# A change to a kernel

A Trainium2 kernel in raw Bass. Each change is traced through the code before it is run; then its result is given, and at the end why.

## The inputs

From the reference program:

~~~python
kernel_name = 'mk_adaln_d2_jaxref_r8_f9ac0c'
~~~

The reference program's inputs, by name, type and shape:

~~~text
L0_attn_J: float32 [4, 1024, 128]
L0_attn_W_Q: float32 [128, 128]
L0_attn_W_K: float32 [128, 128]
L0_attn_gamma: float32 [128]
L0_attn_beta: float32 [128]
L0_ffn_gate_w: float32 [8, 128]
L0_ffn_gate_b: float32 [8]
L0_ffn_w1: float32 [8, 128, 512]
L0_ffn_b1: float32 [8, 512]
L0_ffn_w2: float32 [8, 512, 128]
L0_ffn_b2: float32 [8, 128]
L0_c: float32 [4, 128]
L0_wmod: float32 [128, 768]
L1_attn_W_emb: float32 [2048, 128]
L1_attn_W_anchor: float32 [64, 64]
L1_attn_W_out: float32 [128, 1024]
L1_attn_b_out: float32 [128]
L1_ffn_w1_w: float32 [512, 128]
L1_ffn_w1_s: float32 [512]
L1_ffn_w2_w: float32 [512, 128]
L1_ffn_w2_s: float32 [512]
L1_ffn_h1_w: float32 [512, 512]
L1_ffn_h1_s: float32 [512]
L1_ffn_h2_w: float32 [512, 512]
L1_ffn_h2_s: float32 [512]
L1_ffn_w3_w: float32 [128, 512]
L1_ffn_w3_s: float32 [128]
L1_c: float32 [4, 128]
L1_wmod: float32 [128, 768]
~~~

## The kernel

This version passes the check below. Parts that the changes do not touch are left out, as marked.

~~~python
from contextlib import ExitStack
import concourse.bass as bass
from concourse import mybir
ALU = mybir.AluOpType
ACT = mybir.ActivationFunctionType
F32 = mybir.dt.float32
F32R = mybir.dt.float32r
I32 = mybir.dt.int32
U32 = mybir.dt.uint32
X = mybir.AxisListType.X
B, N, D = 4, 1024, 128
T = N // 128
G, GT = 2, 4
GW = GT * 128
E, HC = 8, 4
# ... lines 16 to 21 left out
NT = (B * N * TOP_K + E * (GW - 1)) // GW
DUMMY = E * REGION
NCOL = 9
C1A0, SA0, C1B0, SB0, GA1, GABO, C1B1, SB1, GBS3 = range(NCOL)
NROW = 5
R_GG, R_GBETA, R_GB0, R_C1A1, R_SA1 = range(NROW)
# ... lines 28 to 31 left out
    def __init__(self, sem, jobs, by=1):
        self.sem, self.jobs, self.by = sem, list(jobs), by
        self.at = {job: i for i, job in enumerate(self.jobs)}
# ... lines 35 to 41 left out
    def raise_(self, job):
        assert self.jobs[self.raised % len(self.jobs)] == job, (job, self.jobs[self.raised % len(self.jobs)])
        self.raised += 1
        return self.sem, self.by
class Once:
    def __init__(self, sem, jobs):
        self.sem, self.jobs = sem, list(jobs)
        self.at = {job: i for i, job in enumerate(self.jobs)}
        self.raised = 0
    def done(self, job):
        return self.sem, self.at[job] + 1
    def raise_(self, job):
        assert self.jobs[self.raised] == job, (job, self.jobs[self.raised])
        self.raised += 1
        return self.sem, 1
def build(nc, ins, out):
    ctx = ExitStack()
    with ctx:
        def sb(name, shape, dt=F32):
            return ctx.enter_context(nc.sbuf_tensor(name, shape, dt))
        def sem(name):
            return ctx.enter_context(nc.semaphore(name))
        def f(ap):
            return ap.bitcast(F32)
        xa = sb("xa", [128, B, T, 128])
# ... lines 67 to 73 left out
        rows = sb("rows", [128, B, NROW, 128])
        modt = sb("modt", [128, B, NCOL])
        ident = sb("ident", [128, 128])
        wwt = sb("wwt", [128, 128])
        ltri = sb("ltri", [128, 128], F32R)
        ones_r = sb("ones_r", [128, 128], F32R)
# ... lines 80 to 83 left out
        gateb = sb("gateb", [128, E])
        fs = sb("fs", [128, 4 * HC + 1])
        neghalf = sb("neghalf", [128, T])
        jv = sb("jv", [128, 32])
        order = sb("order", [128, E])
        erow = sb("erow", [128, E])
# ... lines 90 to 102 left out
        rest = sb("rest", [128, 4])
        flag = sb("flag", [1, 1])
        flag_i = sb("flag_i", [1, 1], I32)
        bout = sb("bout", [128, 1])
        stats = sb("stats", [128, T, 6])
        LNS = ("L0a", "L0i", "L0b", "L1a", "L1b")
        mv = {k: sb(f"mv_{k}", [128, T, 2]) for k in LNS}
        ve = {k: sb(f"ve_{k}", [128, T]) for k in LNS}
        rs = {k: sb(f"rs_{k}", [128, 2, T]) for k in LNS}
# ... lines 112 to 118 stand in the diff
        eq = sb("eq", [128, T, E])
        best = sb("best", [128, 4, T])
        chosen = sb("chosen", [128, B, TOP_K, T, E])
        place = sb("place", [128, TOP_K, T, E])
        rank = sb("rank", [128, T, E])
        posf = sb("posf", [128, B, TOP_K, T])
        sel = sb("sel", [128, T, E], F32R)
        tot = sb("tot", [128, E], F32R)
# ... lines 127 to 136 left out
        def at(name, kb, shape, dt=F32):
            return nc.alloc_sbuf_tensor_at(name, shape, dt, offset=arena_at + kb * 1024)
# ... lines 139 to 151 left out
        ones_f = at("ones_f", 53, [128, 128])
        zeros = at("zeros", 54, [128, GT, 128])
# ... lines 154 to 160 stand in the diff
        wm = at("wm", 80, [128, 2, 768])
        mod = at("mod", 88, [128, 2, 6, 128])
# ... lines 163 to 173 left out
        mcnt = at("mcnt", 76, [128, E])
# ... lines 175 to 184 left out
        ps = ctx.enter_context(nc.psum_tensor("ps", [128, 8, 512], F32))
# ... lines 186 to 189 left out
        gs2, ts, cs, bs, tiles_ = range(G), range(T), range(HC), range(B), range(NT)
        bgs = [(b, g) for b in bs for g in gs2]
        l_mod, l_mod1, l_ln, l_small, l_rows, l_scr, l_ffn, l_emb, l_dummy, l_pad = (sem(n) for n in
            ("mod_loaded", "mod1_loaded", "gamma_beta_loaded", "small_loaded", "rows_loaded", "rows_written",
             "ffn_loaded", "emb_loaded", "dummy_written", "pads_written"))
        l_x = [sem(f"x_loaded{b}") for b in bs]
        l_w = [sem(f"w_loaded{q}") for q in range(4)]
        w_stored = [sem(f"w_stored{q}") for q in range(4)]
        scattered = [sem(f"scattered{b}") for b in bs]
        u_pool, u_silu = sem("consts_made"), sem("silu_made")
        pe_setup = Once(sem("pe_setup"), ["raw0", "raw1", "ww", "cols", "iota"])
        dve_setup = Once(sem("dve_setup"), ["mod", "rows", "modt", "wwt", "consts", "jv"])
        w_hi, w_lo = Once(sem("w_hi"), range(4)), [sem(f"w_lo{q}") for q in range(4)]
        f_hi, f_lo = Once(sem("f_hi"), range(4)), sem("f_lo")
# ... lines 204 to 210 stand in the diff
        act_h0T, act_h0 = Once(sem("act_h0T"), bgs), Once(sem("act_h0"), bgs)
        act_h1T, act_h1 = Once(sem("act_h1T"), bgs), Once(sem("act_h1"), bgs)
        act_gs, act_th = Once(sem("act_gs"), bs), Once(sem("act_th"), bs)
# ... lines 214 to 222 stand in the diff
        jcs = [(j, c) for j in tiles_ for c in cs]
# ... lines 224 to 226 left out
        mp_x, mp_f, mp_s, mp_y = (Once(sem(n), o) for n, o in
                                  (("mp_x", tiles_), ("mp_f", jcs), ("mp_s", tiles_), ("mp_y", tiles_)))
        ma_hi, ma_gelu, ma_y = (Once(sem(n), o) for n, o in (("ma_hi", tiles_), ("ma_gelu", jcs), ("ma_y", tiles_)))
        md_lo, md_split, md_y = (Once(sem(n), o) for n, o in (("md_lo", tiles_), ("md_split", jcs), ("md_y", tiles_)))
        def loaded(sems, j):
            return sems[j % len(sems)], 16 * (j // len(sems) + 1)
        out_stored = [[sem(f"out_stored{i}{g}") for g in gs2] for i in range(2)]
        gathered = [sem(f"gathered{g}") for g in gs2]
# ... lines 235 to 262 left out
        for k in ("L1a", "L1b"):
            for n, d in (("dve_var", var), ("dve_norm", norm), ("pool_rs", root)):
                ev = Events(sem(f"{n}_{k}"), gs2)
# ... lines 266 to 278 left out
        dve_rest, pe_rest, dve_flag = sem("dve_rest"), sem("pe_rest"), sem("dve_flag")
        dve_prod = Events(sem("dve_prod"), [(g, c) for g in gs2 for c in cs])
        pool_mul = Events(sem("pool_mul"), gs2)
        pool_h = Events(sem("pool_h"), gs2)
        pool_asum = Events(sem("pool_asum"), range(1, T))
        every = [v for v in list(locals().values()) if isinstance(v, Events)]
        every = [v for i, v in enumerate(every) if v not in every[:i] and v not in ln_events] + ln_events
        sets = {(0, "ab"): 0, (0, "h1"): 1, (0, "h2"): 0, (1, "ab"): 1, (1, "h1"): 0, (1, "h2"): 1}
# ... lines 287 to 292 stand in the diff
        def over_tiles(row, b, n):
            return rows[:, b, row, :].unsqueeze(1).broadcast_to([128, n, 128])
        block = ctx.enter_context(nc.Block())
        def by_tile(ap):
            return ap.rearrange("(p t) d -> p t d", t=T)
        @block.sync
        def _(sp):
            def load(dst, src, s):
                sp.dma_start(dst, src).then_inc(s, 16)
            for ev in every:
                sp.sem_inc(ev.sem, ev.credit())
# ... lines 304 to 308 left out
            load(gb_rows[0:B, 1, :], ins["beta"].partition_broadcast(B), l_ln)
            for dst, src in [(wkq[:, 0, :], ins["W_K"]), (wkq[:, 1, :], ins["W_Q"]), (gatew[:, :], ins["gate_w"]),
# ... lines 311 to 323 stand in the diff
            sp.wait_ge(l_scr, 16)
            load(rows[:, :, :, :].rearrange("p b r d -> p (b r d)"),
# ... lines 326 to 347 left out
            def weights(j):
                sp.reg_load(which, expert[0:1, j:j + 1])
                load(f(wbuf[:, j % 3]).rearrange("p w s n -> p (w s n)"),
                     wsplit[bass.ds(sp.snap(which), 1)].rearrange("o p n -> p (o n)"), m_w[j % 3])
# ... lines 352 to 387 left out
        def _(pool):
            gp = nc.gpsimd
# ... lines 390 to 393 left out
            gp.memset(oh_f[:, :], 0.0).then_inc(u_pool, 1)
# ... lines 395 to 403 left out
                pool.wait_ge(u_pool, 8 if base == 0 else 9)
            gp.memset(zeros[:, :, :], 0.0).then_inc(u_pool, 1)
            def rstd(k, b):
# ... lines 407 to 412 stand in the diff
                for t in part:
# ... lines 414 to 435 stand in the diff
                for t in range(g * GT, (g + 1) * GT):
# ... lines 437 to 440 left out
            def rstd1(k, g, b):
                pool.wait_ge(*var[k].now(g, b))
                gp.tensor_tensor(rs[k][:, 0, g * GT:(g + 1) * GT], ve[k][:, g * GT:(g + 1) * GT], neghalf[:, 0:GT],
                                 ALU.pow).then_inc(*root[k].raise_(g))
# ... lines 445 to 483 left out
        def _(act):
            sc = nc.scalar
# ... lines 486 to 489 left out
            def from_psum(bank, dst, ev, job, func=ACT.Copy, **kw):
                sc.activation(dst, ps[:, bank, :], func, **kw).then_inc(*ev.raise_(job))
            def expert_hi(q):
                act.wait_ge(l_w[q], 32)
                if q >= 2:
                    act.wait_ge(w_stored[q - 2], 16)
                copy(parts[q % 2][:, :, :, :, :].rearrange("p e w s n -> p w e s n")[:, :, :, 0, :], raw[q % 2][:, :, :, :])\
                    .then_inc(*w_hi.raise_(q))
            def normalize(k, src, dst, b, ev):
                act.wait_ge(*dve_nmr[k].done(b))
                for t in ts:
                    last = sc.activation(dst[:, t, :], src[:, t, :], ACT.Identity, scale=rs[k][:, b % 2, t:t + 1],
                                         bias=nmr[k][:, b % 2, t:t + 1])
                    if t % GT == GT - 1:
                        last.then_inc(*ev.raise_((b, t // GT)))
            def z_made(b):
                if b >= 2:
                    act.wait_ge(*pe_zT.done((b - 2, 1)))
                normalize("L0a", xa[:, b], z[:, b % 2], b, act_z)
            def zb_made(b):
                if b >= 2:
                    act.wait_ge(*pe_zbT.done((b - 2, 1)))
                normalize("L0b", xa[:, b], zb[:, b % 2], b, act_zb)
# ... lines 513 to 525 stand in the diff
                    act.wait_ge(*pe_P.done(b - 1))
                copy(gs[:, :], ps[:, 1, 0:128]).then_inc(*act_gs.raise_(b))
            def h1T_out(b, g):
                act.wait_ge(*pe_zbT.done((b, g)))
# ... lines 530 to 541 stand in the diff
                    act.wait_ge(*dve_w.done(b - 1))
                sc.activation(th[:, :], gap[:, :], ACT.Tanh, scale=0.5).then_inc(*act_th.raise_(b))
            act.wait_ge(l_mod, 32)
# ... lines 545 to 575 stand in the diff
            act.wait_ge(u_emb, 1)
            copy(a_raw[:, :], ps[:, 2:4, :].rearrange("p a n -> p (a n)"), scale=DH ** -0.5).then_inc(u_anch, 1)
            act.wait_ge(u_anch, 1)
            copy(anch[:, 0, :], a_raw[:, :]).then_inc(u_anch_hi, 1)
            act.wait_ge(u_emb, 2)
            for i, k in enumerate((4, 0)):
                copy(vout[:, i * 1024:(i + 1) * 1024], ps[:, k:k + 2, :].rearrange("p a n -> p (a n)")).then_inc(u_vout, 1)
            def x_hi(j):
                act.wait_ge(*mp_x.done(j))
                if j >= 2:
                    act.wait_ge(*mp_f.done((j - 2, HC - 1)))
                from_psum(0, hT[:, j % 2, 0, :], ma_hi, j)
            def gelu(j, c):
# ... lines 589 to 591 left out
                bias = b1sel[:, j, c:c + 1]
# ... lines 593 to 632 left out
            def hidden(g, part, b, midway=None):
# ... lines 634 to 638 left out
                for c in cs:
                    m = 2 * c if part == "ab" else {"h1": 8, "h2": 12}[part] + c
                    act.wait_ge(*pe_ffn.now((g, "a" if part == "ab" else part, c), b))
                    if part == "ab":
# ... lines 643 to 646 left out
                        sc.activation(ring[:, 2 * (c % 2), :], ps[:, 2 + m % 4, :], ACT.Silu,
                                      scale=fs[:, c:c + 1]).then_inc(*act_ffn.raise_((g, part, c)))
# ... lines 649 to 727 left out
        def _(dve):
# ... lines 729 to 732 left out
            def settle(own, ins_):
                chain = chains[own]
                chain[1] += 1
                ins_.then_inc(chain[0], 1)
                dve.wait_ge(chain[0], chain[1])
# ... lines 738 to 740 left out
            def norm_stats(own, k, at_, srcs):
                n = len(srcs)
                for i, s in enumerate(srcs):
                    last = v.bn_stats(stats[:, i, :], s)
                settle_alone(own, last)
                for i in range(n):
                    last = v.bn_aggr(mv[k][:, at_ + i, :], stats[:, i, :])
                settle(own, last)
                return v.tensor_scalar(ve[k][:, at_:at_ + n], mv[k][:, at_:at_ + n, 1], EPS, None, ALU.add)
            def split(own, dst_hi, dst_lo, src, ev, job):
                settle(own, v.tensor_copy(dst_hi, src))
                v.tensor_tensor(dst_lo, src, f(dst_hi), ALU.subtract).then_inc(*ev.raise_(job))
            def over_e(ap):
                return ap.unsqueeze(2).broadcast_to([128, T, E])
            def over_t(ap):
                return ap.unsqueeze(1).broadcast_to([128, T, E])
            def over_j(ap, n=E):
                return ap.unsqueeze(1).broadcast_to([128, NT, n])
            def first_stats(b):
                dve.wait_ge(l_x[b], 16)
                norm_stats("rows", "L0a", 0, [xa[:, b, t, :] for t in ts]).then_inc(*dve_var["L0a"].raise_(b))
            def minus_mean(k, b):
                dve.wait_ge(*pool_rs[k].done(b))
                v.scalar_tensor_tensor(nmr[k][:, b % 2, :], mv[k][:, :, 0], -1.0, rs[k][:, b % 2, :], ALU.mult, ALU.mult)\
                    .then_inc(*dve_nmr[k].raise_(b))
# ... lines 766 to 805 stand in the diff
                for k, src in enumerate((gt, g2)):
                    settle(own, v.tensor_tensor(eq[:, :, :], src[:, :, :], over_e(best[:, 2 * k, :]), ALU.is_equal))
# ... lines 808 to 816 left out
                v.tensor_tensor(sel[:, :, :], chosen[:, b, 0], chosen[:, b, 1], ALU.add).then_inc(*dve_sel.raise_(b))
                dve.wait_ge(*dve_sel.done(b))
            def totals(b):
                settle("rows", v.tensor_reduce(tsum[:, :], f(sel[:, :, :]).rearrange("p t e -> p e t"), X, ALU.add))
                dve.wait_ge(*pe_rank.done(b))
                v.tensor_tensor(tot[:, :], f(tot[:, :]), tsum[:, :], ALU.add).then_inc(*dve_tot.raise_(b))
            def weights(b):
                dve.wait_ge(*act_th.done(b))
                v.tensor_scalar(wgt[:, b, 0, :], th[:, :], 0.5, 0.5, ALU.mult, ALU.add)
                v.tensor_scalar(wgt[:, b, 1, :], th[:, :], -0.5, 0.5, ALU.mult, ALU.add).then_inc(*dve_w.raise_(b))
# ... lines 827 to 833 stand in the diff
                                            rank[:, :, :].unsqueeze(1).broadcast_to([128, TOP_K, T, E]), ALU.mult))
                settle(own, v.tensor_reduce(posf[:, b], place[:, :, :, :], X, ALU.add))
                v.tensor_copy(pos[:, b], posf[:, b]).then_inc(*dve_pos.raise_(b))
# ... lines 837 to 843 stand in the diff
                settle(own, v.tensor_reduce(mten[:, 0, 0:E], mcmp[:, :, :], X, ALU.add))
# ... lines 845 to 880 left out
            def remainders(q, i):
                dve.wait_ge(*w_hi.done(q))
                v.tensor_tensor(parts[q % 2][:, :, i, 1, :], raw[q % 2][:, i], f(parts[q % 2][:, :, i, 0, :]),
                                ALU.subtract).then_inc(w_lo[q], 1)
# ... lines 885 to 904 left out
            r_ = all_rows[0:B]
# ... lines 906 to 909 left out
            v.tensor_copy(r_[:, R_SA1, :], mod[0:B, 1, 0, :]).then_inc(*dve_setup.raise_("rows"))
# ... lines 911 to 916 left out
            v.tensor_scalar(modt[:, :, GBS3], pt[:, :, 7], fs[:, 4 * HC:4 * HC + 1], None, ALU.mult).then_inc(*dve_setup.raise_("modt"))
# ... lines 918 to 921 left out
            v.tensor_copy(ones_r[:, :], ones_f[:, :]).then_inc(*dve_setup.raise_("consts"))
# ... lines 923 to 928 left out
            v.tensor_scalar(tot[:, :], jv[:, 0:E], 0.0, None, ALU.mult)
            v.tensor_tensor(upto[:, :, :], jv[:, 0:E].unsqueeze(1).broadcast_to([128, E, E]),
# ... lines 931 to 965 stand in the diff
                w, at_, n = L1_PARTS[i]
                dve.wait_ge(*f_hi.done(i))
                v.tensor_tensor(w[:, 1, :], ffn_raw[:, at_:at_ + n], f(w[:, 0, :]), ALU.subtract).then_inc(f_lo, 1)
# ... lines 969 to 972 left out
            for i in range(4):
                last = v.tensor_reduce(rest[:, i:i + 1], f(L1_PARTS[i][0][:, 1, :]), X, ALU.max, apply_absolute_value=True)
            settle("rows", last)
            v.tensor_reduce(rest[:, 0:1], rest[:, :], X, ALU.max).then_inc(dve_rest, 1)
            dve.wait_ge(pe_rest, 1)
            settle("rows", v.tensor_reduce(flag[:, :], ps[0:1, 7, 0:128], X, ALU.max))
            settle("rows", v.tensor_scalar(flag[:, :], flag[:, :], 0.0, None, ALU.is_gt))
            v.tensor_copy(flag_i[:, :], flag[:, :]).then_inc(dve_flag, 1)
            def x_lo(j):
                dve.wait_ge(*ma_hi.done(j))
# ... lines 983 to 1025 left out
            def normalized(k, g, b):
                dve.wait_ge(*root[k].now(g, b))
                for i in range(GT):
                    t = g * GT + i
                    dst = hn[:, t, :] if k == "L1a" else misc[:, g, i * 128:(i + 1) * 128]
# ... lines 1031 to 1110 left out
            for b in bs:
# ... lines 1112 to 1132 left out
                for j in range(4):
                    dve.wait_ge(*pe_fin.now(("C", j), b))
                    src = ps[:, 2 + j, :].rearrange("p (k n) -> p k n", k=2)
# ... lines 1136 to 1165 left out
        def _(pe):
            te = nc.tensor
            def transposes(bank, srcs, rows_=128):
                for i, s in enumerate(srcs):
                    last_ = te.transpose(ps[0:rows_, bank, i * 128:(i + 1) * 128], s, ident[:, :])
                return last_
# ... lines 1172 to 1177 left out
            def tiles(x, g):
                return [x[:, t, :] for t in range(g * GT, (g + 1) * GT)]
            def quarters(x):
# ... lines 1181 to 1228 stand in the diff
            def ranks(b):
# ... lines 1230 to 1236 stand in the diff
                    last = te.matmul(r_[:, (t + 1) * E:], ones_r[:, :],
                                     sel[:, t, :].unsqueeze(1).broadcast_to([128, n, E]),
                                     start=False, stop=False, skip_group_check=True)
                last = te.matmul(r_, ones_r[:, :], tot[:, :].unsqueeze(1).broadcast_to([128, T, E]),
                                 start=False, stop=True)
                last.then_inc(*pe_rank.raise_(b))
# ... lines 1243 to 1251 left out
            te.matmul(ps[:, 4, 0:128], wkq[:, 0, :], wkq[:, 1, :], start=True, stop=True).then_inc(*pe_setup.raise_("ww"))
            pe.wait_ge(u_pool, 7)
            pe.wait_ge(*dve_setup.done("mod"))
            for j, (l, at_) in enumerate([(0, 1), (0, 0), (0, 4), (0, 3), (1, 2), (1, 4), (1, 3), (1, 5)]):
                last = te.transpose(ps[:, 1, j * B:(j + 1) * B], mod[0:B, l, at_, :], ident[0:B, 0:B])
            last.then_inc(*pe_setup.raise_("cols"))
# ... lines 1258 to 1294 stand in the diff
                last = te.matmul(ps[:, 2 + h // 8, (h % 8) * A:(h % 8 + 1) * A],
                                 w_emb[0:64, h * 128:(h + 1) * 128], w_oa[0:64, 0, 0:A], start=True, stop=True)
            last.then_inc(u_emb, 1)
            for h in range(H):
                last = te.matmul(ps[:, (4, 5, 0, 1)[h // 4], (h % 4) * 128:(h % 4 + 1) * 128],
                                 w_emb[64:128, h * 128:(h + 1) * 128], w_oa[64:128, h, :], start=True, stop=True)
            last.then_inc(u_emb, 1)
            pe.wait_ge(dve_rest, 1)
            te.transpose(ps[0:1, 7, 0:128], rest[:, 0:1], ident[:, :]).then_inc(pe_rest, 1)
            pe.wait_ge(dve_flag, 1)
            pe.nop(nofuse=True)
            inexact = pe.alloc_register("inexact")
            pe.reg_load(inexact, flag_i[0:1, 0:1])
            def x_transposed(j):
# ... lines 1309 to 1311 left out
                transposes(0, [xs[:, j % 3, i, :] for i in range(GT)]).then_inc(*mp_x.raise_(j))
# ... lines 1313 to 1555 left out
~~~

## The check

Each version is built for the chip and then run in the instruction-level simulator with its race detector on. The run must end, and the outputs must be finite and agree with the reference within bounds. A version can fail by a data race, a semaphore race, a deadlock, NaN or inf, wrong values, a read of memory that it has not written, or a refusal by the build. The simulator fills memory that was never written with NaN and refuses most reads of bytes that still belong to an earlier tile.

## Change 1, to the kernel above

~~~diff
--- before.py
+++ after.py
@@ -112,7 +112,6 @@
         nmr = {k: sb(f"nmr_{k}", [128, 2, T]) for k in ("L0a", "L0b")}
         silu = sb("silu", [128, 8])
         gs = sb("gs", [128, 128])
-        pm = sb("pm", [128, 128])
         pmean = sb("pmean", [128, 1])
         gt = sb("gt", [128, T, E])
         g2 = sb("g2", [128, T, E])
@@ -154,7 +153,8 @@
         z = at("z", 56, [128, 2, T, 128])
         h0T = at("h0T", 64, [128, 2, G, GW])
         h0 = at("h0", 72, [128, T, 128])
-        pcat = at("pcat", 76, [128, 2, 256])
+        pm = at("pm", 76, [128, 2, 128])
+        pcat = at("pcat", 77, [128, 2, 128])
         zb = at("zb", 80, [128, 2, T, 128])
         h1T = at("h1T", 88, [128, 2, G, GW])
         h1 = at("h1", 96, [128, 2, T, 128])
@@ -204,7 +204,7 @@
         u_emb, u_anch, u_anch_hi, u_vout = (sem(n) for n in ("emb_made", "anch_made", "anch_hi", "vout_made"))
         pe_zT, pe_h0 = Once(sem("pe_zT"), bgs), Once(sem("pe_h0"), bgs)
         pe_gram, pe_P = Once(sem("pe_gram"), bs), Once(sem("pe_P"), bs)
-        pe_jn = Once(sem("pe_jn"), [(b, u) for b in bs for u in range(4)])
+        pe_raw, pe_jn = Once(sem("pe_raw"), bgs), Once(sem("pe_jn"), bgs)
         pe_zbT, pe_h1 = Once(sem("pe_zbT"), bgs), Once(sem("pe_h1"), bgs)
         pe_gate, pe_rank, pe_cnt = Once(sem("pe_gate"), bs), Once(sem("pe_rank"), bs), sem("pe_cnt")
         act_z, act_zb = Once(sem("act_z"), bgs), Once(sem("act_zb"), bgs)
@@ -214,9 +214,9 @@
         dve_var = {k: Once(sem(f"dve_var_{k}"), bs) for k in ("L0a", "L0i", "L0b")}
         dve_nmr = {k: Once(sem(f"dve_nmr_{k}"), bs) for k in ("L0a", "L0b")}
         pool_rs = {k: Once(sem(f"pool_rs_{k}"), bs) for k in ("L0a", "L0i", "L0b")}
-        dve_beta = Once(sem("dve_beta"), bs)
-        dve_pcat = Once(sem("dve_pcat"), bs)
-        dve_x1 = Once(sem("dve_x1"), [(b, u) for b in bs for u in range(4)])
+        pool_beta = Once(sem("pool_beta"), bs)
+        dve_pm, dve_pcat = Once(sem("dve_pm"), bs), Once(sem("dve_pcat"), bs)
+        dve_x1 = Once(sem("dve_x1"), bgs)
         dve_gt, dve_gap, dve_sel, dve_w = (Once(sem(n), bs) for n in ("dve_gt", "dve_gap", "dve_sel", "dve_w"))
         dve_rank, dve_pos = Once(sem("dve_rank"), bs), Once(sem("dve_pos"), bs)
         dve_tot, dve_meta, dve_ypos = Once(sem("dve_tot"), bs), sem("dve_meta"), sem("dve_ypos")
@@ -287,6 +287,7 @@
         set_free = {(0, "ab"): (pe_fin, ("O", 1)), (0, "h1"): (pe_fin, ("O", 1)),
                     (0, "h2"): (pe_ffn, (0, "h1", 3)), (1, "ab"): (pe_ffn, (0, "h2", 3)),
                     (1, "h1"): (pe_ffn, (0, "y")), (1, "h2"): (pe_ffn, (1, "h1", 3))}
+        ZB = (0, 6)
         L1_PARTS = [(fab, 0, 1024), (fh1, 1024, 2048), (fh2, 3072, 2048), (fy, 5120, 512)]
         def col(j, b):
             return modt[:, b, j:j + 1]
@@ -311,13 +312,12 @@
                              (bout[:, :], ins["b_out"]), (fs[:, :], ins["scales"]), (b1[:, :], ins["b1"]),
                              (b2[:, :], ins["b2"]), (gateb[:, :], ins["gate_b"].partition_broadcast(128))]:
                 load(dst, src, l_small)
-            load(xa[:, 1], by_tile(ins["x"][1]), l_x[1])
+            for b in range(1, B):
+                load(xa[:, b], by_tile(ins["x"][b]), l_x[b])
             def expert_weights(q):
                 for i, w in enumerate(("w1", "w2")):
                     load(raw[q % 2][:, i].rearrange("p e n -> p (e n)"), ins[w][:, q * 1024:(q + 1) * 1024], l_w[q])
             expert_weights(0)
-            for b in range(2, B):
-                load(xa[:, b], by_tile(ins["x"][b]), l_x[b])
             sp.wait_ge(*dve_setup.done("rows"))
             load(scratch.rearrange("b (r d) -> b r d", r=NROW), all_rows[0:B], l_scr)
             expert_weights(1)
@@ -407,6 +407,10 @@
                 pool.wait_ge(*dve_var[k].done(b))
                 gp.tensor_tensor(rs[k][:, b % 2, :], ve[k][:, :], neghalf[:, :], ALU.pow)\
                     .then_inc(*pool_rs[k].raise_(b))
+            def beta(b):
+                pool.wait_ge(*act_z.done((b, 1)))
+                pool.wait_ge(l_rows, 16)
+                gp.tensor_tensor(xa[:, b], xa[:, b], over_tiles(R_GBETA, b, T), ALU.add).then_inc(*pool_beta.raise_(b))
             def scatter(b, part):
                 pool.wait_ge(*act_h1.done((b, 1)))
                 pool.wait_ge(*dve_pos.done(b))
@@ -414,22 +418,24 @@
                     for k in range(TOP_K):
                         gp.indirect_dma_start(disp, bass.IndirectOffsetOnAxis(pos[:, b, k, t:t + 1].bitcast(U32), 0),
                                               h1[:, b % 2, t, :], None).then_inc(scattered[b], 16)
-            rstd("L0a", 0)
-            for r in range(B + 3):
-                if 0 <= r - 3:
-                    scatter(r - 3, range(3, 5))
-                if 0 <= r - 1 < B:
-                    rstd("L0i", r - 1)
-                if 0 <= r - 3:
-                    scatter(r - 3, range(5, 7))
-                if r + 1 < B:
-                    rstd("L0a", r + 1)
-                if 0 <= r - 3:
-                    scatter(r - 3, range(7, T))
-                if 0 <= r - 1 < B:
-                    rstd("L0b", r - 1)
-                if 0 <= r - 2 < B:
-                    scatter(r - 2, range(0, 3))
+            for b in range(3):
+                rstd("L0a", b)
+            beta(0)
+            beta(1)
+            rstd("L0i", 0)
+            beta(2)
+            rstd("L0b", 0)
+            rstd("L0a", 3)
+            rstd("L0i", 1)
+            beta(3)
+            for b in bs:
+                scatter(b, range(0, 2))
+                if b + 1 < B:
+                    rstd("L0b", b + 1)
+                scatter(b, range(2, 4))
+                if b + 2 < B:
+                    rstd("L0i", b + 2)
+                scatter(b, range(4, T))
             def gather(b, g):
                 if b:
                     pool.wait_ge(*dve_comb.now(g, b - 1))
@@ -513,13 +519,13 @@
             def h0T_out(b, g):
                 act.wait_ge(*pe_zT.done((b, g)))
                 if b >= 2:
-                    act.wait_ge(*pe_jn.done((b - 2, 3)))
-                from_psum(0, h0T[:, b % 2, g, :], act_h0T, (b, g), ACT.Identity, scale=col(C1A0, b), bias=col(SA0, b))
+                    act.wait_ge(*pe_jn.done((b - 2, 1)))
+                from_psum(ZB[g], h0T[:, b % 2, g, :], act_h0T, (b, g), ACT.Identity, scale=col(C1A0, b), bias=col(SA0, b))
             def h0_out(b, g):
                 act.wait_ge(*pe_h0.done((b, g)))
                 if b:
                     act.wait_ge(*pe_gram.done(b - 1))
-                from_psum(0, h0[:, g * GT:(g + 1) * GT, :].rearrange("p t d -> p (t d)"), act_h0, (b, g))
+                from_psum(ZB[g], h0[:, g * GT:(g + 1) * GT, :].rearrange("p t d -> p (t d)"), act_h0, (b, g))
             def gram_out(b):
                 act.wait_ge(*pe_gram.done(b))
                 if b:
@@ -530,12 +536,12 @@
                 if b >= 2:
                     act.wait_ge(*pe_gate.done(b - 2))
                     act.wait_ge(*pe_h1.done((b - 2, 1)))
-                from_psum(6, h1T[:, b % 2, g, :], act_h1T, (b, g), ACT.Identity, scale=col(C1B0, b), bias=col(SB0, b))
+                from_psum(7, h1T[:, b % 2, g, :], act_h1T, (b, g), ACT.Identity, scale=col(C1B0, b), bias=col(SB0, b))
             def h1_out(b, g):
                 act.wait_ge(*pe_h1.done((b, g)))
                 if b >= 2:
                     act.wait_ge(scattered[b - 2], TOP_K * T * 16)
-                from_psum(6, h1[:, b % 2, g * GT:(g + 1) * GT, :].rearrange("p t d -> p (t d)"), act_h1, (b, g))
+                from_psum(7, h1[:, b % 2, g * GT:(g + 1) * GT, :].rearrange("p t d -> p (t d)"), act_h1, (b, g))
             def tanh(b):
                 act.wait_ge(*dve_gap.done(b))
                 if b:
@@ -545,31 +551,34 @@
             sc.activation(silu[:, :], silu[:, :], ACT.Silu).then_inc(u_silu, 1)
             act.wait_ge(u_pool, 5)
             load_table(ACT.Tanh)
+            def first_half(b):
+                for g in gs2:
+                    h0T_out(b, g)
+                for g in gs2:
+                    h0_out(b, g)
             z_made(0)
+            act.wait_ge(*dve_setup.done("modt"))
+            first_half(0)
+            z_made(1)
+            gram_out(0)
+            z_made(2)
             expert_hi(0)
-            act.wait_ge(*dve_setup.done("modt"))
-            for r in range(B + 2):
-                b1_, b2_, b3_ = r, r - 1, r - 2
-                s1, s2, s3, ahead = b1_ < B, 0 <= b2_ < B, b3_ >= 0, b1_ + 1 < B
-                for g in gs2:
-                    if s1:
-                        h0T_out(b1_, g)
-                    if s3:
-                        h1T_out(b3_, g)
-                    if s1:
-                        h0_out(b1_, g)
-                    if s3:
-                        h1_out(b3_, g)
-                if s1:
-                    gram_out(b1_)
-                if ahead:
-                    z_made(b1_ + 1)
-                if s3:
-                    tanh(b3_)
-                if s2:
-                    zb_made(b2_)
-                if r < 3:
-                    expert_hi(r + 1)
+            first_half(1)
+            for b in bs:
+                zb_made(b)
+                if b + 1 < B:
+                    gram_out(b + 1)
+                for g in gs2:
+                    h1T_out(b, g)
+                for g in gs2:
+                    h1_out(b, g)
+                if b == 0:
+                    z_made(3)
+                if b + 2 < B:
+                    first_half(b + 2)
+                tanh(b)
+                if b + 1 < B:
+                    expert_hi(b + 1)
             act.wait_ge(l_ffn, 16)
             for i, (w, at_, n) in enumerate(L1_PARTS):
                 copy(w[:, 0, :], ffn_raw[:, at_:at_ + n]).then_inc(*f_hi.raise_(i))
@@ -766,40 +775,38 @@
             def centred(b):
                 own = "rows"
                 dve.wait_ge(*pe_P.done(b))
-                settle(own, v.scalar_tensor_tensor(pm[:, :], ps[:, 1, 128:256], D ** -0.5, ident[:, :], ALU.mult, ALU.add))
-                settle(own, v.tensor_reduce(pmean[:, :], pm[:, :], X, ALU.add))
+                if b >= 2:
+                    dve.wait_ge(*pe_jn.done((b - 2, 1)))
+                v.scalar_tensor_tensor(pm[:, b % 2, :], ps[:, 1, 128:256], D ** -0.5, ident[:, :], ALU.mult, ALU.add)\
+                    .then_inc(*dve_pm.raise_(b))
+                dve.wait_ge(*dve_pm.done(b))
+                settle(own, v.tensor_reduce(pmean[:, :], pm[:, b % 2, :], X, ALU.add))
                 settle(own, v.tensor_scalar(pmean[:, :], pmean[:, :], -1.0 / D, None, ALU.mult))
-                if b >= 2:
-                    dve.wait_ge(*pe_jn.done((b - 2, 3)))
-                settle(own, v.tensor_scalar(pcat[:, b % 2, 0:128], pm[:, :], pmean[:, :], None, ALU.add))
-                v.tensor_tensor(pcat[:, b % 2, 128:256], pcat[:, b % 2, 0:128], rows[:, b, R_GG, :], ALU.mult)\
+                v.scalar_tensor_tensor(pcat[:, b % 2, :], pm[:, b % 2, :], pmean[:, :], rows[:, b, R_GG, :], ALU.add, ALU.mult)\
                     .then_inc(*dve_pcat.raise_(b))
-            def jn(t, part):
-                at_ = (t % 2) * 256 + part * 128
-                return ps[:, 2 + t // 2, at_:at_ + 128]
+            def jn(t, bank):
+                return ps[:, bank + t // GT, (t % GT) * 128:(t % GT + 1) * 128]
             def inner_stats(b):
-                for u in range(4):
-                    dve.wait_ge(*pe_jn.done((b, u)))
-                norm_stats("rows", "L0i", 0, [jn(t, 0) for t in ts]).then_inc(*dve_var["L0i"].raise_(b))
+                for g in gs2:
+                    dve.wait_ge(*pe_raw.done((b, g)))
+                norm_stats("rows", "L0i", 0, [jn(t, 2) for t in ts]).then_inc(*dve_var["L0i"].raise_(b))
             def residual_1(b):
                 dve.wait_ge(*pool_rs["L0i"].done(b))
-                dve.wait_ge(*dve_beta.done(b))
-                for t in ts:
-                    last = v.scalar_tensor_tensor(xa[:, b, t, :], jn(t, 1), rs["L0i"][:, b % 2, t:t + 1], xa[:, b, t, :],
-                                                  ALU.mult, ALU.add)
-                    if t % 2:
-                        last.then_inc(*dve_x1.raise_((b, t // 2)))
-                dve.wait_ge(*dve_x1.done((b, 3)))
-            def beta(b):
-                dve.wait_ge(*act_z.done((b, 1)))
-                v.tensor_tensor(xa[:, b], xa[:, b], over_tiles(R_GBETA, b, T), ALU.add).then_inc(*dve_beta.raise_(b))
+                dve.wait_ge(*pool_beta.done(b))
+                for g in gs2:
+                    dve.wait_ge(*pe_jn.done((b, g)))
+                    for t in range(g * GT, (g + 1) * GT):
+                        last = v.scalar_tensor_tensor(xa[:, b, t, :], jn(t, 4), rs["L0i"][:, b % 2, t:t + 1], xa[:, b, t, :],
+                                                      ALU.mult, ALU.add)
+                    last.then_inc(*dve_x1.raise_((b, g)))
+                dve.wait_ge(*dve_x1.done((b, 1)))
             def second_stats(b):
                 v.memset(pad[:, :], 0.0)
                 norm_stats("rows", "L0b", 0, [xa[:, b, t, :] for t in ts]).then_inc(*dve_var["L0b"].raise_(b))
             def choose(b):
                 own = "rows"
                 dve.wait_ge(*pe_gate.done(b))
-                v.tensor_tensor(gt[:, :, :], ps[:, 7, 256:320].rearrange("p (t e) -> p t e", t=T), over_t(gateb[:, :]),
+                v.tensor_tensor(gt[:, :, :], ps[:, 1, 256:320].rearrange("p (t e) -> p t e", t=T), over_t(gateb[:, :]),
                                 ALU.add).then_inc(*dve_gt.raise_(b))
                 dve.wait_ge(*dve_gt.done(b))
                 settle(own, v.tensor_reduce(best[:, 0, :], gt[:, :, :], X, ALU.max))
@@ -827,7 +834,7 @@
             def positions(b):
                 own = "rows"
                 dve.wait_ge(*pe_rank.done(b))
-                v.tensor_tensor(rank[:, :, :], ps[:, 7, 320:384].rearrange("p (t e) -> p t e", t=T), over_t(erow[:, :]),
+                v.tensor_tensor(rank[:, :, :], ps[:, 1, 320:384].rearrange("p (t e) -> p t e", t=T), over_t(erow[:, :]),
                                 ALU.add).then_inc(*dve_rank.raise_(b))
                 dve.wait_ge(*dve_rank.done(b))
                 settle(own, v.tensor_tensor(place[:, :, :, :], chosen[:, b],
@@ -837,7 +844,7 @@
             def plan_tiles():
                 own = "rows"
                 dve.wait_ge(pe_cnt, 1)
-                settle(own, v.tensor_copy(mcnt[:, :], ps[:, 7, 384:392]))
+                settle(own, v.tensor_copy(mcnt[:, :], ps[:, 1, 384:392]))
                 v.tensor_tensor(padrow[:, :], mcnt[:, :], erow[:, :], ALU.add)
                 settle(own, v.tensor_tensor(mcmp[:, :, :], mcnt[:, :].unsqueeze(2).broadcast_to([128, E, E]),
                                             thr[:, :].unsqueeze(1).broadcast_to([128, E, E]), ALU.is_gt))
@@ -931,35 +938,36 @@
                             jv[:, 0:E].unsqueeze(2).broadcast_to([128, E, E]), ALU.is_le).then_inc(*dve_setup.raise_("jv"))
             dve.wait_ge(*dve_setup.done("jv"))
             dve.wait_ge(l_rows, 16)
-            for i in range(2):
-                remainders(0, i)
-            for r in range(B + 2):
-                b1_, b2_, b3_ = r, r - 1, r - 2
-                s1, s2, s3, ahead = b1_ < B, 0 <= b2_ < B, b3_ >= 0, b1_ + 1 < B
-                if s2:
-                    inner_stats(b2_)
-                if ahead:
-                    first_stats(b1_ + 1)
-                if s1:
-                    beta(b1_)
-                if s2:
-                    residual_1(b2_)
-                    second_stats(b2_)
-                if ahead:
-                    minus_mean("L0a", b1_ + 1)
-                if s3:
-                    choose(b3_)
-                if s2:
-                    minus_mean("L0b", b2_)
-                if s1:
-                    centred(b1_)
-                if s3:
-                    positions(b3_)
-                    totals(b3_)
-                    weights(b3_)
-                if r < 3:
-                    for i in range(2):
-                        remainders(r + 1, i)
+            def both(q):
+                for i in range(2):
+                    remainders(q, i)
+            first_stats(1)
+            minus_mean("L0a", 1)
+            first_stats(2)
+            minus_mean("L0a", 2)
+            centred(0)
+            inner_stats(0)
+            both(0)
+            residual_1(0)
+            second_stats(0)
+            first_stats(3)
+            minus_mean("L0b", 0)
+            minus_mean("L0a", 3)
+            for b in bs:
+                if b + 1 < B:
+                    centred(b + 1)
+                    inner_stats(b + 1)
+                choose(b)
+                if b + 1 < B:
+                    residual_1(b + 1)
+                positions(b)
+                totals(b)
+                if b + 1 < B:
+                    second_stats(b + 1)
+                weights(b)
+                if b + 1 < B:
+                    both(b + 1)
+                    minus_mean("L0b", b + 1)
             plan_tiles()
             y_positions()
             for i in range(4):
@@ -1181,48 +1189,65 @@
                 return [x[:, t * 128:(t + 1) * 128] for t in range(GT)]
             def z_transposed(b, g):
                 pe.wait_ge(*act_z.done((b, g)))
-                if g or b:
-                    pe.wait_ge(*act_h0.done((b, 0) if g else (b - 1, 1)))
-                transposes(0, tiles(z[:, b % 2], g)).then_inc(*pe_zT.raise_((b, g)))
+                if b:
+                    pe.wait_ge(*act_h0.done((b - 1, g)))
+                transposes(ZB[g], tiles(z[:, b % 2], g)).then_inc(*pe_zT.raise_((b, g)))
             def h0_back(b, g):
                 pe.wait_ge(*act_h0T.done((b, g)))
-                transposes(0, quarters(h0T[:, b % 2, g, :])).then_inc(*pe_h0.raise_((b, g)))
+                transposes(ZB[g], quarters(h0T[:, b % 2, g, :])).then_inc(*pe_h0.raise_((b, g)))
             def gram(b):
+                if b:
+                    pe.wait_ge(*dve_pm.done(b - 1))
+                if b >= 2:
+                    pe.wait_ge(*dve_rank.done(b - 2))
                 for g in gs2:
                     pe.wait_ge(*act_h0.done((b, g)))
-                if b:
-                    pe.wait_ge(*dve_pcat.done(b - 1))
-                for t in ts:
-                    last = te.matmul(ps[:, 1, 0:128], h0[:, t, :], h0[:, t, :], start=t == 0, stop=t == T - 1)
+                    for t in range(g * GT, (g + 1) * GT):
+                        last = te.matmul(ps[:, 1, 0:128], h0[:, t, :], h0[:, t, :], start=t == 0, stop=t == T - 1)
                 last.then_inc(*pe_gram.raise_(b))
             def product(b):
                 pe.wait_ge(*act_gs.done(b))
                 te.matmul(ps[:, 1, 128:256], wwt[:, :], gs[:, :], start=True, stop=True).then_inc(*pe_P.raise_(b))
-            def jn(b):
+            def first_half(b):
+                for g in gs2:
+                    z_transposed(b, g)
+                for g in gs2:
+                    h0_back(b, g)
+                gram(b)
+                product(b)
+            def rows_times(b, bank, mat, g, ev):
+                for t in range(g * GT, (g + 1) * GT):
+                    last = te.matmul(ps[:, bank + g, (t % GT) * 128:(t % GT + 1) * 128],
+                                     h0T[:, b % 2, g, (t % GT) * 128:(t % GT + 1) * 128], mat, start=True, stop=True)
+                last.then_inc(*ev.raise_((b, g)))
+            def jn_raw(b):
+                pe.wait_ge(*dve_pm.done(b))
+                if b:
+                    pe.wait_ge(*dve_var["L0i"].done(b - 1))
+                for g in gs2:
+                    rows_times(b, 2, pm[:, b % 2, :], g, pe_raw)
+            def jn_centred(b):
                 pe.wait_ge(*dve_pcat.done(b))
-                for u in range(4):
+                for g in gs2:
                     if b:
-                        pe.wait_ge(*dve_x1.done((b - 1, u)))
-                    for i in range(2):
-                        t = 2 * u + i
-                        last = te.matmul(ps[:, 2 + u, i * 256:(i + 1) * 256],
-                                         h0T[:, b % 2, t // GT, (t % GT) * 128:(t % GT + 1) * 128], pcat[:, b % 2, :],
-                                         start=True, stop=True)
-                    last.then_inc(*pe_jn.raise_((b, u)))
+                        pe.wait_ge(*dve_x1.done((b - 1, g)))
+                    rows_times(b, 4, pcat[:, b % 2, :], g, pe_jn)
             def zb_transposed(b, g):
                 pe.wait_ge(*act_zb.done((b, g)))
                 if g or b:
-                    pe.wait_ge(*act_h1.done((b, 0) if g else (b - 1, 1)))
-                transposes(6, tiles(zb[:, b % 2], g)).then_inc(*pe_zbT.raise_((b, g)))
+                    pe.wait_ge(*(act_h1T.done((b, 0)) if g else act_h1.done((b - 1, 1))))
+                transposes(7, tiles(zb[:, b % 2], g)).then_inc(*pe_zbT.raise_((b, g)))
             def h1_back(b, g):
-                pe.wait_ge(*act_h1T.done((b, g)))
-                transposes(6, quarters(h1T[:, b % 2, g, :])).then_inc(*pe_h1.raise_((b, g)))
+                pe.wait_ge(*(act_h1.done((b, 0)) if g else act_h1T.done((b, 1))))
+                transposes(7, quarters(h1T[:, b % 2, g, :])).then_inc(*pe_h1.raise_((b, g)))
             def gates(b):
                 pe.wait_ge(*act_h1T.done((b, 1)))
                 if b:
                     pe.wait_ge(*dve_rank.done(b - 1))
+                if b + 1 < B:
+                    pe.wait_ge(*dve_pm.done(b + 1))
                 for t in ts:
-                    last = te.matmul(ps[:, 7, 256 + t * E:256 + (t + 1) * E],
+                    last = te.matmul(ps[:, 1, 256 + t * E:256 + (t + 1) * E],
                                      h1T[:, b % 2, t // GT, (t % GT) * 128:(t % GT + 1) * 128], gatew[:, :],
                                      start=True, stop=True)
                 last.then_inc(*pe_gate.raise_(b))
@@ -1230,7 +1255,7 @@
                 pe.wait_ge(*dve_sel.done(b))
                 if b:
                     pe.wait_ge(*dve_tot.done(b - 1))
-                r_ = ps[:, 7, 320:384]
+                r_ = ps[:, 1, 320:384]
                 last = te.matmul(r_, ltri[:, :], sel[:, :, :].rearrange("p t e -> p (t e)"), start=True, stop=False)
                 for t in range(T - 1):
                     n = T - 1 - t
@@ -1258,37 +1283,36 @@
             pe.wait_ge(*dve_setup.done("consts"))
             te.matmul(ps[:, 5, 0:128], ones_r[:, :], ltri[:, :], start=True, stop=True).then_inc(*pe_setup.raise_("iota"))
             pe.wait_ge(*dve_setup.done("wwt"))
-            for r in range(B + 2):
-                b1_, b2_, b3_ = r, r - 1, r - 2
-                s1, s2, s3 = b1_ < B, 0 <= b2_ < B, b3_ >= 0
-                if r == 0:
-                    pe.wait_ge(*dve_setup.done("modt"))
-                if r == 1:
-                    pe.wait_ge(*dve_setup.done("jv"))
-                if s2:
-                    jn(b2_)
-                for g in gs2:
-                    if s1:
-                        z_transposed(b1_, g)
-                    if s3:
-                        zb_transposed(b3_, g)
-                    if s1:
-                        h0_back(b1_, g)
-                    if s3:
-                        h1_back(b3_, g)
-                if s1:
-                    gram(b1_)
-                if s3:
-                    gates(b3_)
-                if s1:
-                    product(b1_)
-                if s3:
-                    ranks(b3_)
+            pe.wait_ge(*dve_setup.done("modt"))
+            first_half(0)
+            jn_raw(0)
+            jn_centred(0)
+            first_half(1)
+            pe.wait_ge(*dve_setup.done("jv"))
+            for b in bs:
+                for g in gs2:
+                    zb_transposed(b, g)
+                gates(b)
+                if b + 1 < B:
+                    jn_raw(b + 1)
+                for g in gs2:
+                    h1_back(b, g)
+                if b + 1 < B:
+                    jn_centred(b + 1)
+                if b + 2 < B:
+                    for g in gs2:
+                        z_transposed(b + 2, g)
+                ranks(b)
+                if b + 2 < B:
+                    for g in gs2:
+                        h0_back(b + 2, g)
+                    gram(b + 2)
+                    product(b + 2)
             pe.wait_ge(*dve_tot.done(B - 1))
             pe.wait_ge(*dve_rank.done(B - 1))
-            te.matmul(ps[:, 7, 384:392], ones_r[:, :], tot[:, :], start=True, stop=True).then_inc(pe_cnt, 1)
+            te.matmul(ps[:, 1, 384:392], ones_r[:, :], tot[:, :], start=True, stop=True).then_inc(pe_cnt, 1)
             pe.wait_ge(l_emb, 3 * 16)
-            pe.wait_ge(*dve_x1.done((B - 1, 3)))
+            pe.wait_ge(*dve_x1.done((B - 1, 1)))
             for g in gs2:
                 pe.wait_ge(*act_h0.done((B - 1, g)))
             for h in range(H):
~~~

### Trace

1. Hunks in order.
- `pm` leaves `sb`. It becomes `at("pm", 76, [128, 2, 128])`, and `pcat` shrinks to 1 KiB at 77.
- Semaphores: `pe_raw` is new. `pe_jn` and `dve_x1` go per (b, g). `pool_beta` replaces `dve_beta`, and `dve_pm` is new.
- `ZB = (0, 6)`.
- SP: `xa[:, 1..3]` load before `expert_weights(0)`.
- Pool: `beta` added, and the `rstd`/`beta`/`scatter` order rewritten.
- ACT: h0 work in banks 0 and 6, h1 work in bank 7, loop rewritten.
- DVE: `centred`, `jn` (banks 2-3 raw, 4-5 centred), `inner_stats`, `residual_1`. Gate, rank and count move from bank 7 to bank 1. Loop rewritten.
- PE: the same bank moves, new waits, loop rewritten. The count matmul goes to `ps[:, 1, 384:392]`.

2. Arena. `pm` is 2*128*4 = 1024 bytes at 76-77 KiB, and `pcat` takes 77-78. Together they fill the old `pcat` range. `mcnt` at 76 overlaps `pm[:, 0]`. It is written in `plan_tiles`, after DVE waited for `pe_raw` (3, g) in `inner_stats(3)`, so the PE reads of `pm` are over. Closed.

3. `pm` and `pcat` reuse. `centred(b)` for b >= 2 has `dve.wait_ge(*pe_jn.done((b - 2, 1)))`. PE issues `jn_raw(b-2)` before `jn_centred(b-2)`, and the Trainium skill's TensorE page says matmuls complete in program order. Both slots are free. The new `scalar_tensor_tensor` takes SBUF operands and a [128, 1] scalar, which is legal.

4. Bank 1 in the main loop. Can gram, product, gate and rank meet a reader?
- `gram(1)` waits `dve_pm` 0. `gram(2)` waits `dve_pm` 1 and `dve_rank` 0.
- `product(b)` waits `act_gs` b.
- `gates(0)` waits `dve_pm` 1. `gates(3)` waits `dve_rank` 2, with `dve_pm` 3 already waited for in `gates(2)`.
- `ranks(b)` waits `dve_sel` b, which follows the `gt` read.

The accumulating groups (`gram`, `ranks`) are each contiguous on PE, so no other `start=True` falls inside one. The PSUM page's warning about a second `first_mm` in an open group does not apply. Closed.

5. Banks 0, 6 and 7. `z_transposed(b, g)` waits `act_h0` (b-1, g), and `h0_back` waits `act_h0T` (b, g). In bank 7 the chain is zbT(0,0), h1T(0,0), zbT(0,1), h1T(0,1), h1 back(0,0), out, back(0,1), out. `zb_transposed(1, 0)` waits `act_h1` (0, 1). Closed.

6. Banks 2-5. `jn_raw(b)` waits `dve_var["L0i"]` b-1, after the statistics have read. `jn_centred(b)` waits `dve_x1` (b-1, g). For b = 0, bank 5 was the iota bank, but `dve_pcat` 0 comes after DVE's own wait for "jv". Closed.

7. Deadlock, first trips.
- ACT runs z0, first_half(0), z1, gram_out(0), z2, expert_hi(0), first_half(1), zb(0).
- DVE runs to `centred(0)`, which needs `pe_P` 0, which needs `act_gs` 0; that precedes z2 on ACT.
- Pool's `beta(2)` needs `act_z` 2, which needs `dve_nmr` 2, issued before `centred(0)`. Then L0b 0, L0a 3 and L0i 1 follow.
- In trip b = 1, `zb_made(1)` needs L0b 1, which Pool issues after `scatter(0, range(0, 2))`; that needs `dve_pos` 0 and `act_h1` (0, 1), both available.
- In trip b = 2, `h1_out(2, g)` waits `scattered[0]` at 256, which finishes before `scatter(1)` starts.

No cycle appears in the printed lines.

8. Statistics slots with period 2: `rs["L0a"][:, b % 2]` and `nmr["L0a"][:, b % 2]`. Slot 0 serves b = 0 and b = 2. ACT reads slot 0 in `z_made(0)`, through `scale=rs[k][:, b % 2, t:t + 1]` and `bias=nmr[k][:, b % 2, t:t + 1]`, for eight activations. It then raises `act_z` (0, 0) and (0, 1).

9. What holds the second writer? Pool runs `for b in range(3): rstd("L0a", b)` before `beta(0)`. `rstd("L0a", 2)` waits only for `dve_var["L0a"]` 2. DVE raises that in `first_stats(2)`, which waits only `l_x[2]`, after `minus_mean("L0a", 1)`, which waits only `pool_rs` 1. None of these is raised by ACT after z0.

10. Is there an indirect path? The waiters on `act_z` (0, *) are PE `z_transposed(0, g)` and Pool `beta(0)`. `beta(0)` stands after all three `rstd` calls. PE's transposes raise `pe_zT`, and DVE's first wait downstream of that is `centred(0)`, issued after `minus_mean("L0a", 2)`. DVE's "jv" wait reaches back only to PE's "iota", issued before `z_transposed(0)`. `l_rows` reaches back to "rows" and the scratch store, not to z0.

So Pool's write of `rs["L0a"][:, 0, :]` for b = 2, and DVE's write of `nmr["L0a"][:, 0, :]` in `minus_mean("L0a", 2)`, are unordered with ACT's reads for b = 0.

The old order had `beta(0)` on DVE in round 0, with `dve.wait_ge(*act_z.done((b, 1)))`, before `first_stats(2)` in round 1. That wait moved to Pool, behind the write. This is a write-after-read race.

11. The same slots later. For b = 3 in slot 1, `rstd("L0a", 3)` follows `beta(1)`, which waits `act_z` (1, 1). DVE's `minus_mean` 3 follows that Pool result. Only b = 2 is open.

12. Count matmul in bank 1. `plan_tiles` reads `ps[:, 1, 384:392]` after `pe_cnt`. PE goes on to the embedding matmuls. Their second loop uses `(4, 5, 0, 1)[h // 4]`, and its last quarter writes bank 1, columns 384:512 included. The waits between are `l_emb`, `dve_x1` and `act_h0`; none follows the DVE copy, unless the left-out SP lines gate `l_emb` on it. Bank 7 formerly avoided this, since its next write waits `dve_rest`. A second possible race.

13. Ranking. The `rs`/`nmr` slot 0 overwrite comes first and lacks an order on every printed path. The bank 1 count comes much later and depends partly on unseen lines. No deadlock, illegal operand or space growth was found. The forecast is a data race on the L0a scale and bias between ACT's `z_made(0)` and the Pool and DVE writes for b = 2.

Verdict before the run: it fails with a data race (chance of passing: 6 in 100).

### Result

The version failed with a data race.

~~~text
RaceCondition: Single-core race (core 0)
WRITE(rs_L0a) without proper synchronization with prior op READ(rs_L0a) which is Activation instruction #3, but this WRITE is only synchronized with Activation instructions through #1.
Prior Instruction I-1374 : ACT Activation wait:S[dve_nmr_L0a]>=1 out=[dt.float32@z_66_set:[[2048, 128], [1, 128]]] in=[dt.float32@xa_set:[[4096, 128], [1, 128]], dt.float32@nmr_L0a_set:[[16, 128], [1, 1]], dt.float32@rs_L0a_set:[[16, 128], [1, 1]], 0] func=ActivationFunctionType.Identity 
Current Instruction I-763 :  PL TensorTensor wait:S[dve_var_L0a]>=3 out=[dt.float32@rs_L0a_set:[[16, 128], [1, 8]]] in=[dt.float32@ve_L0a_set:[[8, 128], [1, 8]], dt.float32@neghalf_set:[[8, 128], [1, 8]]] op=AluOpType.pow  update:S[pool_rs_L0a]++1
~~~

## Trying a fix

Steps 8 to 10 found this: I-763 (`dve_var_L0a` >= 3) is Pool's b = 2 `rstd`, I-1374 (`dve_nmr_L0a` >= 1) belongs to ACT's `z_made(0)`. Pool must wait for `act_z` (0, 1). Step 12's count returns to bank 7, after `act_h1` (3, 1).

~~~diff
--- before.py
+++ after.py
@@ -420,4 +420,6 @@
                                               h1[:, b % 2, t, :], None).then_inc(scattered[b], 16)
             for b in range(3):
+                if b >= 2:
+                    pool.wait_ge(*act_z.done((b - 2, 1)))
                 rstd("L0a", b)
             beta(0)
@@ -845,5 +847,5 @@
                 own = "rows"
                 dve.wait_ge(pe_cnt, 1)
-                settle(own, v.tensor_copy(mcnt[:, :], ps[:, 1, 384:392]))
+                settle(own, v.tensor_copy(mcnt[:, :], ps[:, 7, 384:392]))
                 v.tensor_tensor(padrow[:, :], mcnt[:, :], erow[:, :], ALU.add)
                 settle(own, v.tensor_tensor(mcmp[:, :, :], mcnt[:, :].unsqueeze(2).broadcast_to([128, E, E]),
@@ -1311,5 +1313,6 @@
             pe.wait_ge(*dve_tot.done(B - 1))
             pe.wait_ge(*dve_rank.done(B - 1))
-            te.matmul(ps[:, 1, 384:392], ones_r[:, :], tot[:, :], start=True, stop=True).then_inc(pe_cnt, 1)
+            pe.wait_ge(*act_h1.done((B - 1, 1)))
+            te.matmul(ps[:, 7, 384:392], ones_r[:, :], tot[:, :], start=True, stop=True).then_inc(pe_cnt, 1)
             pe.wait_ge(l_emb, 3 * 16)
             pe.wait_ge(*dve_x1.done((B - 1, 1)))
~~~

Pool's new wait orders its `rs` write after ACT's reads, and DVE's `nmr` write follows through `pool_rs`. `z_made(0)` needs only the b = 0 statistics, so no cycle appears. The count follows ACT's last bank 7 read, and the bank's next printed write waits `dve_rest`. `act_h1` (3, 1) needs `scattered[1]`, which does not depend on the count. Left-out lines remain the main risk. Chance of passing: 80 in 100.

The patched version passed the check.

The run confirms the wait on `act_z` (0, 1): the reported race is gone and no deadlock appeared, though the patched version was not run on a chip. It cures the fault. Pool's b = 2 `rstd` can no longer overlap `z_made(0)`, and the count's move to bank 1 is given up. No run tested the count hunk alone, so a bank 1 race is not proven.

## Why change 1 failed

The rule, from the message, is that a write must be synchronized with the prior read; with two slots picked by `b % 2`, the b = 2 write must follow the b = 0 reads. Before the change DVE's own `beta(0)` supplied that wait.

On a chip, the Trainium skill's architecture page calls unsynced access by parallel engines to the same memory a real hazard; an early write would give b = 0 wrong scales (not run).

The trace in hindsight. The forecast was right, by the right cause: steps 8 to 10 decided it.

Step 8 is off in "It then raises `act_z` (0, 0) and (0, 1)": `normalize` raises (0, 0) on the fourth activation and only (0, 1) on the eighth. The finding does not rest on it.

Step 7 is false in "which finishes before `scatter(1)` starts": `scatter(0)` is only issued first. The printed `scatter` has no wait on `scattered`, and the Trainium skill's DMA page says that nothing orders DMAs across the 16 engines.

Step 9 is false in "waits only `l_x[2]`": `norm_stats` also waits on DVE's own chain through `settle`. That chain carries no ACT wait, so the finding stands.

Step 12's bank 1 doubt is not settled by either run and partly rests on left-out SP lines (`l_emb`). The patched version does not have it: the count is back in bank 7, whose next printed write waits for `dve_rest`.

To carry over. When a reorder lets a writer run as many iterations ahead as its buffer has slots, or moves a wait to another engine, check every reused buffer that the old order or the moved wait had been protecting, small per-iteration scale and bias tiles included.
